# A change to a kernel

A Trainium2 kernel in raw Bass. Each change is traced through the code before it is run; then its result is given, and at the end why.

## The inputs

From the reference program:

~~~python
kernel_name = 'mk_adj_preln_d1_adj_r2_6f2ef9'
~~~

The reference program's inputs, by name, type and shape:

~~~text
x: float32 [16, 512, 384]
adj: float32 [16, 512, 512]
L0_gnn_Wl: float32 [2, 384, 384]
L0_gnn_bl: float32 [2, 384]
L0_gnn_Ws: float32 [2, 384, 384]
L0_gnn_bs: float32 [2, 384]
L0_gnn_Wr: float32 [2, 384, 384]
L0_gnn_br: float32 [2, 384]
L0_gnn_ln_w: float32 [2, 384]
L0_gnn_ln_b: float32 [2, 384]
~~~

## The kernel

This version passes the check below. Parts that the changes do not touch are left out, as marked.

~~~python
from contextlib import ExitStack
import concourse.bass as bass
from concourse import mybir
F32 = mybir.dt.float32
F32R = mybir.dt.float32r
# ... lines 6 to 12 stand in the diff
    assert pairs > 2
    TILES = n_rows // P
    KB = dim // P
    EXT = dim + 2
    LINE = 64
    HW_ROW = -(-EXT * 4 // LINE) * (LINE // 4)
    scale = 1.0 / float(dim) ** 0.5
    STEPS = 2 * layers
    assert (TILES, layers) == (4, 2)
# ... lines 22 to 30 stand in the diff
    SCORED = [slice(0, 3), slice(1, 4), slice(2, 4), slice(0, 4, 3)]
    OFF_BLOCKS = [slice(1, 3), slice(2, 4), slice(3, 4), slice(0, 1)]
# ... lines 33 to 35 left out
    EIGHT = (8, 8, 8, 8)
    FOUR = (4, 4, 4, 4)
    THREE = (3, 3, 3, 3)
    ONE = (1, 1, 1, 1)
    N_P = (12, 12, 12, 12)
    N_E = (0, 0, 4, 4)
    N_M = (0, 0, 1, 1)
    N_Z = (4, 4, 0, 0)
    N_HT = (0, 3, 3, 0)
# ... lines 45 to 47 left out
    LEAD_T = KB
    ctx = ExitStack()
    with ctx:
        def sb(name, shape, dt=F32):
            return ctx.enter_context(nc.sbuf_tensor(name, shape, dt))
        def sem(name):
            return ctx.enter_context(nc.semaphore(name))
        w_hi = sb("w_hi", [P, layers, KB, 3 * dim], F32R)
        w_lo = sb("w_lo", [P, layers, KB, 3 * dim], F32R)
        ht_hi = sb("ht_hi", [P, 2, KB, n_rows], F32R)
        ht_lo = sb("ht_lo", [P, 2, KB, n_rows], F32R)
        et_hi = sb("et_hi", [P, TILES, n_rows], F32R)
        et_lo = sb("et_lo", [P, TILES, n_rows], F32R)
        hw_hi = sb("hw_hi", [P, TILES, 2, HW_ROW], F32R)
        hw_lo = sb("hw_lo", [P, TILES, 2, dim], F32R)
        dg = sb("dg", [P, 2, 2, 2, P], F32R)
        e_sb = sb("e_sb", [P, TILES, n_rows])
        adj_sb = [sb(f"adj_{g}", [P, TILES, n_rows]) for g in "ab"]
        x_sb = [sb(f"x_{g}", [P, TILES, dim]) for g in "ab"]
        x_norm = sb("x_norm", [P, TILES, dim])
# ... lines 68 to 74 stand in the diff
        ident = sb("ident", [P, P])
        tri = sb("tri", [P, 2, P])
        diag_junk = sb("diag_junk", [P, TILES, P])
        hs = sb("hs", [P, TILES, EXT])
        minus_half = sb("minus_half", [P, TILES])
# ... lines 80 to 87 left out
        mv = sb("mv", [P, TILES, 2])
        var_eps = sb("var_eps", [P, TILES])
# ... lines 90 to 103 stand in the diff
        max_done = sem("max_done")
        exp_done = sem("exp_done")
# ... lines 106 to 111 left out
        p_freed = sem("p_freed")
# ... lines 113 to 116 left out
        t_ready = sem("t_ready")
# ... lines 118 to 120 left out
        hw_lo_done = sem("hw_lo_done")
        ht_f32_done = sem("ht_f32_done")
        ht_hi_done = sem("ht_hi_done")
        ht_lo_done = sem("ht_lo_done")
        x_stats_done = sem("x_stats_done")
        x_rstd_done = sem("x_rstd_done")
        x_shift_done = sem("x_shift_done")
        x_norm_act_done = sem("x_norm_act_done")
# ... lines 129 to 137 left out
        z_done = sem("z_done")
        centred = sem("centred")
        affine_done = sem("affine_done")
# ... lines 141 to 146 stand in the diff
        vec_loaded = sem("vec_loaded")
        col_loaded = sem("col_loaded")
# ... lines 149 to 151 left out
        w_lo1_done = sem("w_lo1_done")
# ... lines 153 to 155 left out
        XS = 2 * TILES + 1
        X_ACT = 2
        def at(it, s, count, per):
            return it * sum(per) + (sum(per[:s]) + count)
        def place(it, s, unit):
            return it * len(ALL_UNITS) + sum(len(ORDERS[r]) for r in range(s)) + ORDERS[s].index(unit)
        def bank(it, s, *unit):
            return rot_ps[place(it, s, unit) % ROT]
# ... lines 164 to 167 left out
                body(it, it == 0, it == pairs - 1)
        def blocks(columns, which):
# ... lines 170 to 180 stand in the diff
            def load_w(c):
                layer, kb = chunks[c]
                sp.dma_start(w_stages[c], w_t[layer, kb * P:(kb + 1) * P, :]).then_inc(w_loaded[c], 16)
            def load_bias(layer):
# ... lines 185 to 190 stand in the diff
                load_w(c)
# ... lines 192 to 223 stand in the diff
                    if not last:
                        sp.dma_start(x_sb[g][:, :, :], rows(x, it * 2 + (2 + g))).then_inc(x_loaded[g], 16)
            all_pairs(pair)
            sp.wait_ge(out_stored, 16 * (n_graphs * TILES + 1))
        @block.tensor
        def _(pe):
            def products(dst, pairs_of_operands, first=True, last=True):
                n = len(pairs_of_operands)
                for m, (a_hi, a_lo, b_hi, b_lo) in enumerate(pairs_of_operands):
                    pe.matmul(dst, a_hi, b_hi, start=first and m == 0, stop=False)
                    pe.matmul(dst[:, 0:b_lo.shape[1]], a_hi, b_lo, start=False, stop=False)
                    done = pe.matmul(dst, a_lo, b_hi, start=False, stop=last and m == n - 1)
                return done
            pe.wait_ge(zeros_done, 1)
            for _ in range(5):
                pe.matmul(rot_ps[0][:, :], diag_junk[:, 0, :], flat(diag_junk, 0, n_rows), start=True, stop=True)
            pe.wait_ge(consts, 8)
            pe.wait_ge(x_norm_dve_done, TILES - X_ACT)
            pe.wait_ge(x_norm_act_done, X_ACT)
            for db in range(KB):
                for t in range(TILES):
                    done = pe.transpose(rot_ps[(db - KB) % ROT][:, t * P:(t + 1) * P],
                                        x_norm[:, t, db * P:(db + 1) * P], ident[:, :])
                done.then_inc(t_ready, 1)
            def step(it, s, first, last):
                final = last and s == STEPS - 1
                cur, layer = s % 2, s // 2
                a_t = [ht_hi[:, cur], ht_lo[:, cur]]
                def wait_bank(*unit):
# ... lines 253 to 256 left out
                    if before[0] == "P":
                        pe.wait_ge(p_freed, at(turn, r, p_count(*before[1:]), N_P))
                    elif before[0] == "T":
                        pe.wait_ge(ht_lo_done, LEAD_T + at(turn, r, before[1] + 1, THREE))
                    else:
                        pe.wait_ge(m_copied, at(turn, r, 1, N_M))
                def scores(t):
                    pe.wait_ge(c_freed, at(it, s, t + 1, FOUR) - TILES)
                    lo, hi = t * P, (t + 1) * P
                    which = SCORED[t]
                    products(blocks(u_ps[t][:, :], which),
                             [(a_t[0][:, kb, lo:hi], a_t[1][:, kb, lo:hi],
                               blocks(a_t[0][:, kb, :], which), blocks(a_t[1][:, kb, :], which))
                              for kb in range(KB)]).then_inc(u_raw, 1)
                def project(t, n):
                    wait_bank("P", t, n)
                    lo, hi = t * P, (t + 1) * P
                    cols = slice(n * dim, (n + 1) * dim)
                    products(bank(it, s, "P", t, n)[:, 0:dim],
                             [(a_t[0][:, kb, lo:hi], a_t[1][:, kb, lo:hi],
                               w_hi[:, layer, kb, cols], w_lo[:, layer, kb, cols])
                              for kb in range(KB)]).then_inc(p_ready, 1)
                def mirror(t):
                    pe.wait_ge(off_copied, at(it, s, (4, 2, 3, 4)[t], N_OFF))
                    for column, source in MIRRORED[t]:
                        done = pe.transpose(u_ps[t][:, column * P:(column + 1) * P],
# ... lines 283 to 293 stand in the diff
                    wait_bank("M")
                    for t in range(TILES):
                        done = pe.transpose(bank(it, s, "M")[:, t * P:(t + 1) * P],
                                            neg_max[:, t:t + 1].to_broadcast([P, P]), ident[:, :])
                    done.then_inc(m_ready, 1)
                def attend(i):
                    dst = u_ps[i][:, 0:EXT]
                    lo, hi = i * P, (i + 1) * P
                    for m, j in enumerate(j for j in range(TILES) if j != i):
                        if i == 0:
                            pe.wait_ge(et_lo_done, at(it, s, j + 1, FOUR))
                            pe.wait_ge(hw_lo_done, at(it, s, 2 * j + 2, EIGHT))
                        n = int(j < i)
                        products(dst, [(et_hi[:, j, lo:hi], et_lo[:, j, lo:hi],
                                        hw_hi[:, j, n, 0:EXT], hw_lo[:, j, n, :])], first=m == 0, last=False)
                    pe.wait_ge(dg_done, at(it, s, 2 * (i + 1), N_DG))
                    products(dst, [(dg[:, i % 2, 0, n, :], dg[:, i % 2, 1, n, :],
                                    hw_hi[:, i, n, 0:EXT], hw_lo[:, i, n, :])
                                   for n in range(2)], first=False).then_inc(c_ready, 1)
                def first_scores():
                    for kb in range(KB):
                        pe.wait_ge(ht_lo_done, kb + 1)
                        for t in range(TILES):
                            lo, hi, which = t * P, (t + 1) * P, SCORED[t]
                            done = products(blocks(u_ps[t][:, :], which),
                                            [(a_t[0][:, kb, lo:hi], a_t[1][:, kb, lo:hi],
                                              blocks(a_t[0][:, kb, :], which), blocks(a_t[1][:, kb, :], which))],
                                            first=kb == 0, last=kb == KB - 1)
                            if kb == KB - 1:
                                done.then_inc(u_raw, 1)
                if first and s == 0:
                    first_scores()
                else:
                    pe.wait_ge(ht_lo_done, LEAD_T + at(it, s, 0, THREE))
                    for t in range(TILES):
                        scores(t)
                if first and s == 0:
                    pe.wait_ge(w_lo0_done, KB)
                if first and s == 2:
                    pe.wait_ge(w_lo1_done, KB)
# ... lines 334 to 337 left out
                for what in ORDERS[s][2:]:
                    if what[0] == "P":
# ... lines 340 to 370 stand in the diff
                act.activation(ht_hi[:, 0, db, :], rot_ps[(db - KB) % ROT][:, :], ACT.Relu).then_inc(ht_hi_done, 1)
            for c in range(1, KB):
                round_w(c)
            def step(it, s, first, last):
                final = last and s == STEPS - 1
                layer = s // 2
                def copy_off(t):
# ... lines 378 to 380 left out
                    act.activation(u_off[:, OFF_AT[t] * P:OFF_AT[t] * P + width],
                                   u_ps[t][:, first_block * P:first_block * P + width],
                                   ACT.Copy).then_inc(off_copied, 1)
                def exp(t):
                    if layer == 0:
                        act.wait_ge(u_full, at(it, s, MIRROR_ORDER.index(t) + 1, FOUR))
                        act.activation(u_ps[t][:, :], u_ps[t][:, :], ACT.Exp, scale=scale,
# ... lines 388 to 391 left out
                def row_sum(t):
                    act.wait_ge(max_done, at(it, s, t + 1, N_E))
                    act.activation(e_sb[:, t, :], u_ps[t][:, :], ACT.Exp, bias=neg_max[:, t:t + 1],
                                   scale=scale, accum_out=z_sum[:, s % 2, t:t + 1]).then_inc(row_sum_done, 1)
                def copy_max():
                    act.wait_ge(m_ready, at(it, s, 1, N_M))
                    act.activation(m_rows, bank(it, s, "M")[:, :], ACT.Copy).then_inc(m_copied, 1)
                def round_proj(t):
                    for n in range(2):
                        act.wait_ge(p_freed, at(it, s, p_count(t, n), N_P))
                        act.activation(hw_hi[:, t, n, 0:dim], proj[:, t % 2, n, :], ACT.Copy).then_inc(hw_hi_done, 1)
                def round_e(i):
                    act.wait_ge(masked, at(it, s, i + 1, FOUR))
                    act.activation(et_hi[:, i, :], e_sb[:, i, :], ACT.Copy).then_inc(et_hi_done, 1)
                def normalise(before):
                    act.wait_ge(shift_done, at(it, before, 1, N_SHIFT))
                    if before == 0:
                        act.wait_ge(out_stored, it * 128 + 16)
# ... lines 410 to 421 stand in the diff
                                   scale=gamma_t[:, db:db + 1]).then_inc(ht_f32_done, 1)
                    act.wait_ge(ht_f32_done, at(it, s, db + 1, N_HT))
                    act.activation(ht_hi[:, parity, db, :], ht_f32[:, db, :], ACT.Copy).then_inc(ht_hi_done, 1)
# ... lines 425 to 428 left out
                if layer == 0:
# ... lines 430 to 434 left out
                    round_e(0)
                    round_e(1)
# ... lines 437 to 444 stand in the diff
                    round_proj(0)
                    copy_max()
                    exp(0)
                    exp(1)
                    round_proj(1)
                    exp(2)
# ... lines 451 to 474 stand in the diff
                    round_w(KB + 2)
            all_pairs(lambda it, first, last: [step(it, s, first, last) for s in range(STEPS)])
        @block.vector
# ... lines 478 to 505 stand in the diff
                                         in1=ht_hi[:, 0, db, :].bitcast(F32), op0=ALU.max,
                                         op1=ALU.subtract).then_inc(ht_lo_done, 1)
            for c in range(1, KB):
                dve.wait_ge(w_hi_done, c + 1)
                dve.tensor_tensor(w_lo[:, 0, c, :], w_stages[c], w_hi[:, 0, c, :].bitcast(F32),
                                  ALU.subtract).then_inc(w_lo0_done, 1)
            dve.wait_ge(w_lo0_done, KB)
            dve.wait_ge(zeros_done, 1)
            dve.wait_ge(consts, 6)
# ... lines 515 to 522 stand in the diff
                                      accum_out=neg_max[:, t:t + 1]).then_inc(max_done, 1)
                def mask(t):
# ... lines 525 to 527 left out
                    dve.tensor_tensor(e_sb[:, t, :], u_ps[t][:, :], adj_sb[g][:, t, :],
                                      ALU.mult).then_inc(masked, 1)
                def e_low(i):
                    dve.wait_ge(et_hi_done, at(it, s, i + 1, FOUR))
                    dve.tensor_tensor(et_lo[:, i, :], e_sb[:, i, :], et_hi[:, i, :].bitcast(F32),
                                      ALU.subtract).then_inc(et_lo_done, 1)
                def shift_scores(t):
# ... lines 535 to 537 left out
                    dve.scalar_tensor_tensor(out=u_ps[t][:, :], in0=u_ps[t][:, :], scalar=scale, in1=m_rows,
                                             op0=ALU.mult, op1=ALU.add).then_inc(shifted, 1)
                def diagonal(t):
                    dve.wait_ge(masked, at(it, s, t + 1, FOUR))
                    dve.scalar_tensor_tensor(out=diag_junk[:, t, :], in0=e_sb[:, t, t * P:(t + 1) * P],
                                             scalar=1.0, in1=ident[:, :], op0=ALU.mult, op1=ALU.mult,
                                             accum_out=e_diag[:, t:t + 1]).then_inc(diag_done, 1)
                def evacuate(t, n):
                    if first and s in (0, 2) and (t, n) == (0, 0):
                        dve.wait_ge(bias_loaded[layer], 48)
                    dve.wait_ge(p_ready, at(it, s, p_count(t, n), N_P))
                    if n == 2:
                        if t == 0 and s in (1, 2):
                            dve.wait_ge(z_done, at(it, s, 0, N_Z))
                        dst = hs[:, t, 0:dim]
                    else:
                        if t >= 2:
                            dve.wait_ge(hw_lo_done, at(it, s, 2 * t + (n - 3), EIGHT))
                        dst = proj[:, t % 2, n, :]
                    dve.tensor_tensor(dst, bank(it, s, "P", t, n)[:, 0:dim], bias[:, layer, n, :],
                                      ALU.add).then_inc(p_freed, 1)
                def h_low(db):
# ... lines 560 to 571 stand in the diff
                    dve.wait_ge(den_done, at(it, s, nth, ONE))
                    dve.scalar_tensor_tensor(out=den_eps[:, cols], in0=den[:, cols], scalar=1e-12,
                                             in1=den[:, cols], op0=ALU.mult, op1=ALU.mult).then_inc(den_eps_done, 1)
                def variance(cols, nth, aggregated):
                    dve.wait_ge(den_eps_done, at(it, s, nth, ONE))
                    dve.wait_ge(aggr_done, at(it, s, aggregated, FOUR))
                    dve.tensor_tensor(var_eps[:, cols], mv[:, cols, 1], den_eps[:, cols], ALU.add).then_inc(var_done, 1)
                def centre(i):
                    if i == 0 and s == 3:
                        dve.wait_ge(out_stored, it * 128 + 16 * (1 + TILES))
                    if i == 0 and first and s == 2:
                        dve.wait_ge(vec_loaded, 32)
                    dve.scalar_tensor_tensor(out=z[:, i, :], in0=hs[:, i, 0:dim], scalar=mv[:, i, 0:1],
                                             in1=gamma[:, :], op0=ALU.subtract,
                                             op1=ALU.mult).then_inc(centred, 1)
                def affine(t):
                    dve.wait_ge(centred, at(it, s, t + 1, N_E))
                    dve.scalar_tensor_tensor(out=z[:, t, :], in0=z[:, t, :], scalar=rstd[:, t:t + 1],
                                             in1=beta[:, :], op0=ALU.mult,
                                             op1=ALU.add).then_inc(affine_done, 1)
                def add_x(t):
                    if t == 0:
                        dve.wait_ge(x_loaded[g], it * 16 + 16)
                    dve.wait_ge(affine_done, at(it, s, t + 1, N_E))
                    dve.scalar_tensor_tensor(out=z[:, t, :], in0=z[:, t, :], scalar=0.0,
                                             in1=x_sb[g][:, t, :], op0=ALU.max,
                                             op1=ALU.add).then_inc(final_done, 1)
# ... lines 599 to 604 stand in the diff
                    dve.wait_ge(c_ready, at(it, s, i + 1, FOUR))
                    dve.scalar_tensor_tensor(out=hs[:, i, 0:dim + 1], in0=hs[:, i, 0:dim + 1],
                                             scalar=e_diag[:, i:i + 1], in1=u_ps[i][:, 0:dim + 1], op0=ALU.mult,
                                             op1=ALU.add).then_inc(c_freed, 1)
                    if i > 0 and not final:
                        aggregate(i - 1)
                    dve.wait_ge(c_freed, at(it, s, i + 1, FOUR))
# ... lines 612 to 617 stand in the diff
                    evacuate(0, 1)
                    mask(1)
                    mask(2)
                    evacuate(1, 0)
# ... lines 622 to 641 stand in the diff
                        row_max(t)
                    evacuate(0, 1)
                    evacuate(1, 0)
                    evacuate(1, 1)
                    shift_scores(0)
                    shift_scores(1)
                    evacuate(2, 0)
                    shift_scores(2)
                    shift_scores(3)
                    mask(0)
# ... lines 652 to 671 stand in the diff
                    evacuate(1, 2)
                    evacuate(2, 2)
                    e_low(3)
# ... lines 675 to 686 stand in the diff
                        dve.wait_ge(stats_done, at(it, s, i + 1, FOUR))
                        aggregate(i)
# ... lines 689 to 698 left out
                for i in range(TILES):
                    finish(i)
# ... lines 701 to 718 stand in the diff
                                             op0=ALU.mult, op1=ALU.mult).then_inc(shift_done, 1)
                    return
# ... lines 721 to 723 left out
                for t in range(TILES):
                    affine(t)
# ... lines 726 to 733 stand in the diff
            pool.memset(ident[:, :], 0.0).then_inc(consts, 1)
            pool.memset(tri[:, :, :], 1.0).then_inc(consts, 1)
            pool.memset(minus_half[:, :], -0.5).then_inc(consts, 1)
            pool.wait_ge(consts, 3)
            pool.affine_select(out=ident[:, :], in_=ident[:, :], compare_op=ALU.not_equal, fill=1.0,
                               base=0, pattern=[[-1, P]], channel_multiplier=1).then_inc(consts, 1)
            pool.affine_select(out=tri[:, 0, :], in_=tri[:, 0, :], compare_op=ALU.is_gt, fill=0.0,
                               base=0, pattern=[[-1, P]], channel_multiplier=1).then_inc(consts, 1)
# ... lines 742 to 753 stand in the diff
            def split_w(c):
                pool.wait_ge(w_hi_done, c + 1)
                pool.tensor_tensor(w_lo[:, 1, c - KB, :], w_stages[c], w_hi[:, 1, c - KB, :].bitcast(F32),
                                   ALU.subtract).then_inc(w_lo1_done, 1)
            def step(it, s, first, last):
                final = last and s == STEPS - 1
                def set_ones():
                    pool.memset(hs[:, :, dim:EXT], 1.0).then_inc(ones_done, 1)
                def proj_low(t):
                    for n in range(2):
                        pool.wait_ge(hw_hi_done, at(it, s, 2 * t + (n + 1), EIGHT))
                        pool.tensor_tensor(hw_lo[:, t, n, :], proj[:, t % 2, n, :],
                                           hw_hi[:, t, n, 0:dim].bitcast(F32), ALU.subtract).then_inc(hw_lo_done, 1)
                def triangles(i):
                    if i >= 2:
                        pool.wait_ge(c_ready, at(it, s, i - 1, FOUR))
                    for part, src in enumerate((et_hi, et_lo)):
# ... lines 771 to 774 left out
                        block_t = src[:, i, i * P:(i + 1) * P].bitcast(F32)
                        pool.tensor_tensor(dg[:, i % 2, part, :, :], block_t.unsqueeze(1).to_broadcast([P, 2, P]),
                                           tri[:, :, :], ALU.mult).then_inc(dg_done, 1)
                def rstd_of(cols, nth):
                    pool.wait_ge(var_done, at(it, s, nth, ONE))
                    pool.tensor_tensor(rstd[:, cols], var_eps[:, cols], minus_half[:, cols],
# ... lines 781 to 795 stand in the diff
                    proj_low(3)
                    triangles(0)
                    triangles(1)
                if first and s == 1:
                    split_w(KB + 1)
                def close_tile(i):
                    cols = slice(i, i + 1)
                    pool.wait_ge(c_freed, at(it, s, i + 1, FOUR))
                    pool.tensor_scalar(den[:, cols], z_sum[:, s % 2, cols], 1e-10, hs[:, i, dim:dim + 1],
                                       ALU.mult, ALU.add).then_inc(den_done, 1)
                    pool.wait_ge(den_done, at(it, s, i + 1, ONE))
                    pool.tensor_scalar(den_eps[:, cols], den[:, cols], 1e-12, den[:, cols],
                                       ALU.mult, ALU.mult).then_inc(den_eps_done, 1)
                    pool.wait_ge(den_eps_done, at(it, s, i + 1, ONE))
                    pool.wait_ge(aggr_done, at(it, s, i + 1, FOUR))
                    pool.tensor_tensor(var_eps[:, cols], mv[:, cols, 1], den_eps[:, cols], ALU.add).then_inc(var_done, 1)
                    rstd_of(cols, i + 1)
                if final:
# ... lines 814 to 821 left out
                if first and s == 0:
                    split_w(KB)
# ... lines 824 to 831 stand in the diff
    import concourse.bacc as bacc
# ... lines 833 to 839 stand in the diff
        "ln_w0_t": np.transpose(np.reshape(L0_gnn_ln_w[0], (-1, P))),
        "ln_b0_t": np.transpose(np.reshape(L0_gnn_ln_b[0], (-1, P))),
    }
    arrays, args = {}, {}
    for name, value in data.items():
        a = np.ascontiguousarray(value)
        arrays[f"{name}_dram"] = a
        args[name] = nc.dram_tensor(f"{name}_dram", a.shape, mybir.dt.from_np(a.dtype), kind="ExternalInput").ap()
    args["out"] = nc.dram_tensor("out_dram", x.shape, F32, kind="ExternalOutput").ap()
    build_digcn(nc, **args)
    result = run_bass_kernel_spmd(nc, [arrays], core_ids=[0])
    return result.results[0]["out_dram"]
~~~

## The check

Each version is built for the chip and then run in the instruction-level simulator with its race detector on. The run must end, and the outputs must be finite and agree with the reference within bounds. A version can fail by a data race, a semaphore race, a deadlock, NaN or inf, wrong values, a read of memory that it has not written, or a refusal by the build. The simulator fills memory that was never written with NaN and refuses most reads of bytes that still belong to an earlier tile.

## Change 1, to the kernel above

~~~diff
--- before.py
+++ after.py
@@ -6,7 +6,7 @@
 ALU = mybir.AluOpType
 ACT = mybir.ActivationFunctionType
 P = 128
-def build_digcn(nc, x, adj_t, w_t, bl, bs, br, ln_w, ln_b, ln_w0_t, ln_b0_t, out):
+def build_digcn(nc, x, x_t, adj_t, w_t, bl, bs, br, ln_w, ln_b, ln_w0_t, ln_b0_t, out):
     n_graphs, n_rows, dim = x.shape
     layers = w_t.shape[0]
     pairs = n_graphs // 2
@@ -22,9 +22,9 @@
     PROJ = [(t, n) for t in range(TILES) for n in range(2)]
     SELF = [(t, 2) for t in range(TILES)]
     TURN = [("T", db) for db in range(KB)]
-    UNITS_0 = [("P", *p) for p in PROJ + SELF] + TURN
-    UNITS_1 = [("P", *p) for p in PROJ[:4]] + [("M",)] + [("P", *p) for p in PROJ[4:] + SELF] + TURN
-    ORDERS = [UNITS_0, UNITS_0, UNITS_1, UNITS_1]
+    UNITS_0 = [("P", *p) for p in PROJ + SELF]
+    UNITS_1 = [("P", *p) for p in PROJ[:4]] + [("M",)] + [("P", *p) for p in PROJ[4:] + SELF]
+    ORDERS = [UNITS_0, UNITS_0 + TURN, UNITS_1 + TURN, UNITS_1]
     P_ORDER = PROJ + SELF
     ROT = 4
     ALL_UNITS = [(s, u) for s in range(STEPS) for u in ORDERS[s]]
@@ -68,7 +68,7 @@
         z = sb("z", [P, TILES, dim])
         proj = sb("proj", [P, 2, 2, dim])
         u_off = sb("u_off", [P, 6 * P])
-        w_stage = sb("w_stage", [P, 3 * dim])
+        xt_sb = sb("xt_sb", [P, KB, n_rows])
         bias = sb("bias", [P, layers, 3, dim])
         gamma = sb("gamma", [P, dim])
         beta = sb("beta", [P, dim])
@@ -90,14 +90,16 @@
         rstd = sb("rstd", [P, TILES])
         shift = sb("shift", [P, TILES])
         x_stats = sb("x_stats", [P, TILES, 6])
-        x_mv = sb("x_mv", [P, TILES, 2])
+        x_mv = sb("x_mv", [P, 2, 2, TILES])
         x_var_eps = sb("x_var_eps", [P, TILES])
-        x_rstd = sb("x_rstd", [P, TILES])
         x_shift = sb("x_shift", [P, TILES])
         u_ps = [ctx.enter_context(nc.psum_tensor(f"u_ps{t}", [P, n_rows], F32)) for t in range(TILES)]
         rot_ps = [ctx.enter_context(nc.psum_tensor(f"rot_ps{t}", [P, n_rows], F32)) for t in range(ROT)]
+        rows_dram = nc.dram_tensor("rows_dram", [2, 2 * n_rows], F32, kind="Internal").ap()
+        mean_b = x_norm[:, :, :].rearrange("p t n -> p (t n)")[:, 0:n_rows]
+        rstd_b = x_norm[:, :, :].rearrange("p t n -> p (t n)")[:, n_rows:2 * n_rows]
         m_rows = u_off[:, 0:n_rows]
-        ht_f32 = x_norm[:, :, :].rearrange("p t n -> p (t n)").rearrange("p (k n) -> p k n", n=n_rows)
+        ht_f32 = proj[:, :, :, :].rearrange("p a b d -> p (a b d)").rearrange("p (k n) -> p k n", n=n_rows)
         u_raw = sem("u_raw")
         u_full = sem("u_full")
         off_copied = sem("off_copied")
@@ -141,6 +143,11 @@
         final_done = sem("final_done")
         x_first = [sem(f"x_first_{t}") for t in range(TILES)]
         x_norm_loaded = sem("x_norm_loaded")
+        x_rows_stored = [sem(f"x_rows_stored_{g}") for g in "ab"]
+        x_rows_spread = sem("x_rows_spread")
+        xt_loaded = sem("xt_loaded")
+        xt_centred = sem("xt_centred")
+        xt_scaled = sem("xt_scaled")
         x_loaded = [sem(f"x_loaded_{g}") for g in "ab"]
         adj_loaded = [sem(f"adj_loaded_{g}") for g in "ab"]
         bias_loaded = [sem(f"bias_loaded_{layer}") for layer in range(layers)]
@@ -170,11 +177,12 @@
             return columns.rearrange("p (b c) -> p b c", c=P)[:, which, :]
         def rows(dram, graph):
             return dram[graph].rearrange("(t p) n -> p t n", p=P)
+        def stat_rows(dram, graph):
+            return dram[graph].rearrange("(p t) n -> p t n", t=TILES)
         def flat(tile, lo, hi):
             return tile[:, :, :].rearrange("p t n -> p (t n)")[:, lo:hi]
         chunks = [(layer, kb) for layer in range(layers) for kb in range(KB)]
-        w_stages = [flat(e_sb, 0, 3 * dim), flat(z, 0, 3 * dim), w_stage[:, :]]
-        w_stages += [w_stage[:, :]] * KB
+        w_stages = [flat(e_sb, 0, 3 * dim), flat(z, 0, 3 * dim)] + [flat(x_sb[1], 0, 3 * dim)] * (1 + KB)
         block = ctx.enter_context(nc.Block())
         @block.sync
         def _(sp):
@@ -185,6 +193,18 @@
                 for n, vec in enumerate((bl, br, bs)):
                     sp.dma_start(bias[:, layer, n, :],
                                  vec[layer:layer + 1, :].to_broadcast([P, dim])).then_inc(bias_loaded[layer], 16)
+            def load_stat_rows(graph):
+                sp.dma_start(x_norm[:, :, :], stat_rows(x, graph)).then_inc(x_norm_loaded, 16)
+            def load_xt(graph):
+                sp.dma_start(xt_sb[:, :, :], x_t[graph].rearrange("(k p) n -> p k n", p=P)).then_inc(xt_loaded, 16)
+            def store_x_rows(graph):
+                sp.wait_ge(x_rstd_done, graph + 1)
+                sp.dma_start(rows_dram[graph % 2].rearrange("(q p t) -> p q t", q=2, t=TILES),
+                             x_mv[:, graph % 2, :, :]).then_inc(x_rows_stored[graph % 2], 16)
+            def spread_x_rows(graph):
+                sp.wait_ge(x_rows_stored[graph % 2], 16 * ((graph + 1) // 2))
+                sp.dma_start(flat(x_norm, 0, 2 * n_rows),
+                             rows_dram[graph % 2:graph % 2 + 1, :].to_broadcast([P, 2 * n_rows])).then_inc(x_rows_spread, 16)
             for t in range(0, TILES, 2):
                 sp.dma_start(x_norm[:, t, :], rows(x, 0)[:, t, :]).then_inc(x_first[t], 16)
             for c in range(KB):
@@ -192,32 +212,51 @@
             load_bias(0)
             sp.dma_start(adj_sb[0][:, :, :], rows(adj_t, 0)).then_inc(adj_loaded[0], 16)
             sp.wait_ge(t_ready, KB)
-            sp.dma_start(x_norm[:, :, :], rows(x, 1)).then_inc(x_norm_loaded, 16)
+            load_stat_rows(1)
+            load_xt(1)
             sp.dma_start(gamma_t[:, :], ln_w0_t[:, :]).then_inc(col_loaded, 16)
             sp.dma_start(beta_t[:, :], ln_b0_t[:, :]).then_inc(col_loaded, 16)
             sp.dma_start(adj_sb[1][:, :, :], rows(adj_t, 1)).then_inc(adj_loaded[1], 16)
             load_bias(1)
             sp.dma_start(gamma[:, :], ln_w[1:2, :].to_broadcast([P, dim])).then_inc(vec_loaded, 16)
             sp.dma_start(beta[:, :], ln_b[1:2, :].to_broadcast([P, dim])).then_inc(vec_loaded, 16)
-            for g in range(2):
-                sp.dma_start(x_sb[g][:, :, :], rows(x, g)).then_inc(x_loaded[g], 16)
+            sp.dma_start(x_sb[0][:, :, :], rows(x, 0)).then_inc(x_loaded[0], 16)
             sp.wait_ge(w_lo0_done, KB)
             load_w(KB)
+            store_x_rows(1)
+            spread_x_rows(1)
             def pair(it, first, last):
+                next_a, next_b = it * 2 + 2, it * 2 + 3
+                if not last:
+                    sp.wait_ge(xt_scaled, KB * (next_a - 1))
+                    load_stat_rows(next_a)
+                    sp.wait_ge(ht_lo_done, LEAD_T + at(it, 0, KB, THREE))
+                    load_xt(next_a)
                 if first:
-                    for c in range(1, KB):
-                        sp.wait_ge(w_lo1_done, c)
-                        load_w(KB + c)
+                    sp.wait_ge(w_lo1_done, 1)
+                    load_w(KB + 1)
+                if not last:
+                    sp.wait_ge(x_stats_done, next_a * XS + TILES)
+                    load_stat_rows(next_b)
+                    store_x_rows(next_a)
+                    store_x_rows(next_b)
+                    spread_x_rows(next_a)
+                if first:
+                    sp.wait_ge(w_lo1_done, 2)
+                    load_w(KB + 2)
+                    sp.wait_ge(w_lo1_done, KB)
+                    sp.dma_start(x_sb[1][:, :, :], rows(x, 1)).then_inc(x_loaded[1], 16)
                 for g in range(2):
                     s = 2 + g
                     if not last:
                         sp.wait_ge(masked, at(it, s, TILES, FOUR))
                         sp.dma_start(adj_sb[g][:, :, :], rows(adj_t, it * 2 + (2 + g))).then_inc(adj_loaded[g], 16)
                         if g == 0:
+                            sp.wait_ge(xt_scaled, KB * next_a)
+                            spread_x_rows(next_b)
+                        else:
                             sp.wait_ge(ht_lo_done, LEAD_T + at(it, s, KB, THREE))
-                        else:
-                            sp.wait_ge(t_ready, LEAD_T + at(it, s, KB, THREE))
-                        sp.dma_start(x_norm[:, :, :], rows(x, it * 2 + (2 + g))).then_inc(x_norm_loaded, 16)
+                            load_xt(next_b)
                     for t in range(TILES):
                         sp.wait_ge(final_done, it * (2 * TILES) + (TILES * g + t + 1))
                         sp.dma_start(rows(out, it * 2 + g)[:, t, :], z[:, t, :]).then_inc(out_stored, 16)
@@ -283,11 +322,10 @@
                                             u_off[:, source * P:(source + 1) * P], ident[:, :])
                     done.then_inc(u_full, 1)
                 def turn_h(db):
-                    src = z if s in (1, 2) else x_norm
                     wait_bank("T", db)
                     for t in range(TILES):
                         done = pe.transpose(bank(it, s, "T", db)[:, t * P:(t + 1) * P],
-                                            src[:, t, db * P:(db + 1) * P], ident[:, :])
+                                            z[:, t, db * P:(db + 1) * P], ident[:, :])
                     done.then_inc(t_ready, 1)
                 def spread_max():
                     pe.wait_ge(max_done, at(it, s, TILES, N_E))
@@ -340,31 +378,27 @@
                         project(*what[1:])
                     elif what[0] == "M":
                         spread_max()
-                    elif not final:
+                    else:
                         if what[1] == 0:
-                            if s in (1, 2):
-                                pe.wait_ge(z_done, at(it, s, 0, N_Z))
-                            else:
-                                nth = it * 2 + (2 if s == 0 else 3)
-                                pe.wait_ge(x_norm_act_done, X_ACT + TILES * (nth - 1))
+                            pe.wait_ge(z_done, at(it, s, 0, N_Z))
                         turn_h(what[1])
                 for i in range(TILES):
                     attend(i)
             all_pairs(lambda it, first, last: [step(it, s, first, last) for s in range(STEPS)])
         @block.scalar
         def _(act):
-            def x_normalise(count, tiles):
-                act.wait_ge(x_shift_done, count)
-                for t in tiles:
+            def x_normalise_first():
+                act.wait_ge(x_shift_done, 1)
+                for t in range(X_ACT):
                     act.activation(x_norm[:, t, :], x_norm[:, t, :], ACT.Identity, bias=x_shift[:, t:t + 1],
-                                   scale=x_rstd[:, t:t + 1]).then_inc(x_norm_act_done, 1)
+                                   scale=x_mv[:, 0, 1, t:t + 1]).then_inc(x_norm_act_done, 1)
             def round_w(c):
                 layer, kb = chunks[c]
                 act.wait_ge(w_loaded[c], 16)
                 act.activation(w_hi[:, layer, kb, :], w_stages[c], ACT.Copy).then_inc(w_hi_done, 1)
             for t in range(1, TILES, 2):
                 act.dma_start(x_norm[:, t, :], rows(x, 0)[:, t, :]).then_inc(x_first[t], 16)
-            x_normalise(1, range(X_ACT))
+            x_normalise_first()
             round_w(0)
             for db in range(KB):
                 act.wait_ge(t_ready, db + 1)
@@ -410,12 +444,15 @@
                     for t in range(TILES):
                         act.activation(z[:, t, :], hs[:, t, 0:dim], ACT.Identity, bias=shift[:, t:t + 1],
                                        scale=rstd[:, t:t + 1]).then_inc(z_done, 1)
+                def round_x(db):
+                    graph = it * 2 + (1 if s == 0 else 2)
+                    act.wait_ge(xt_scaled, KB * (graph - 1) + (db + 1))
+                    act.activation(ht_hi[:, 1 - s % 2, db, :], xt_sb[:, db, :], ACT.Copy).then_inc(ht_hi_done, 1)
                 def round_h(db):
-                    act.wait_ge(t_ready, LEAD_T + at(it, s, db + 1, THREE))
+                    act.wait_ge(t_ready, LEAD_T + at(it, s, db + 1, N_HT))
                     src, parity = bank(it, s, "T", db)[:, :], 1 - s % 2
-                    if s in (0, 3):
-                        act.activation(ht_hi[:, parity, db, :], src, ACT.Relu).then_inc(ht_hi_done, 1)
-                        return
+                    if db == 0:
+                        act.wait_ge(hw_lo_done, at(it, s, 2 * TILES, EIGHT))
                     if first and s == 1 and db == 0:
                         act.wait_ge(col_loaded, 32)
                     act.activation(ht_f32[:, db, :], src, ACT.Relu, bias=beta_t[:, db:db + 1],
@@ -437,8 +474,6 @@
                     round_proj(1)
                     round_e(2)
                     round_e(3)
-                    if s == 0 and not first:
-                        x_normalise(it * 2 + 2, range(0, 2))
                 else:
                     for t in range(TILES):
                         row_sum(t)
@@ -451,24 +486,16 @@
                     round_e(0)
                     exp(3)
                     round_e(1)
-                    if s == STEPS - 1 and not last:
-                        x_normalise(it * 2 + 3, range(0, 2))
                 if first and s == 1:
                     round_w(KB + 1)
                 round_proj(2)
                 if layer == 1:
                     round_e(2)
                     round_e(3)
-                if s == 0 and not first:
-                    x_normalise(it * 2 + 2, range(2, TILES))
-                elif s == STEPS - 1 and not last:
-                    x_normalise(it * 2 + 3, range(2, TILES))
                 round_proj(3)
-                if first and s == 0:
-                    x_normalise(2, range(TILES))
                 if not final:
                     for db in range(KB):
-                        round_h(db)
+                        round_h(db) if s in (1, 2) else round_x(db)
                 if first and s == 0:
                     round_w(KB)
                 if first and s == 1:
@@ -478,28 +505,29 @@
         def _(dve):
             def x_statistics(t):
                 dve.bn_stats(x_stats[:, t, :], x_norm[:, t, :]).then_inc(x_stats_done, 1)
-            def x_variance(count):
+            def x_variance(graph):
+                dve.wait_ge(x_stats_done, graph * XS + TILES)
                 for t in range(TILES):
-                    dve.bn_aggr(x_mv[:, t, :], x_stats[:, t, :]).then_inc(x_stats_done, 1)
-                dve.wait_ge(x_stats_done, (count - 1) * XS + 2 * TILES)
-                dve.tensor_scalar(x_var_eps[:, :], x_mv[:, :, 1], 1e-5, None, ALU.add).then_inc(x_stats_done, 1)
-            def x_shift_of(count):
-                dve.wait_ge(x_rstd_done, count)
-                dve.scalar_tensor_tensor(out=x_shift[:, :], in0=x_mv[:, :, 0], scalar=-1.0, in1=x_rstd[:, :],
+                    dve.bn_aggr(x_mv[:, graph % 2, :, t], x_stats[:, t, :]).then_inc(x_stats_done, 1)
+                dve.wait_ge(x_stats_done, graph * XS + 2 * TILES)
+                if graph > 0:
+                    dve.wait_ge(x_rstd_done, graph)
+                dve.tensor_scalar(x_var_eps[:, :], x_mv[:, graph % 2, 1, :], 1e-5, None,
+                                  ALU.add).then_inc(x_stats_done, 1)
+            def x_normalise_first():
+                dve.wait_ge(x_rstd_done, 1)
+                dve.scalar_tensor_tensor(out=x_shift[:, :], in0=x_mv[:, 0, 0, :], scalar=-1.0, in1=x_mv[:, 0, 1, :],
                                          op0=ALU.mult, op1=ALU.mult).then_inc(x_shift_done, 1)
-            def x_normalise_rest():
+                dve.wait_ge(x_shift_done, 1)
                 for t in range(X_ACT, TILES):
-                    dve.tensor_scalar(x_norm[:, t, :], x_norm[:, t, :], x_rstd[:, t:t + 1], x_shift[:, t:t + 1],
+                    dve.tensor_scalar(x_norm[:, t, :], x_norm[:, t, :], x_mv[:, 0, 1, t:t + 1], x_shift[:, t:t + 1],
                                       ALU.mult, ALU.add).then_inc(x_norm_dve_done, 1)
             dve.memset(diag_junk[:, :, :], 0.0).then_inc(zeros_done, 1)
             for t in range(TILES):
                 dve.wait_ge(x_first[t], 16)
                 x_statistics(t)
-            dve.wait_ge(x_stats_done, TILES)
-            x_variance(1)
-            x_shift_of(1)
-            dve.wait_ge(x_shift_done, 1)
-            x_normalise_rest()
+            x_variance(0)
+            x_normalise_first()
             for db in range(KB):
                 dve.wait_ge(ht_hi_done, db + 1)
                 dve.scalar_tensor_tensor(out=ht_lo[:, 0, db, :], in0=rot_ps[(db - KB) % ROT][:, :], scalar=0.0,
@@ -515,8 +543,16 @@
             def step(it, s, first, last):
                 final = last and s == STEPS - 1
                 g, layer = s % 2, s // 2
-                early = first and s == 0
-                ahead = None if last else {2: it * 2 + 3, 3: it * 2 + 4}.get(s)
+                next_a, next_b = it * 2 + 2, it * 2 + 3
+                def x_stats_of(graph, tiles):
+                    if tiles[0] == 0:
+                        dve.wait_ge(x_norm_loaded, 16 * graph)
+                    for t in tiles:
+                        x_statistics(t)
+                def x_scale(graph, db):
+                    dve.wait_ge(xt_centred, KB * (graph - 1) + (db + 1))
+                    dve.scalar_tensor_tensor(out=xt_sb[:, db, :], in0=xt_sb[:, db, :], scalar=0.0, in1=rstd_b,
+                                             op0=ALU.max, op1=ALU.mult).then_inc(xt_scaled, 1)
                 def row_max(t):
                     dve.wait_ge(u_full, at(it, s, MIRROR_ORDER.index(t) + 1, FOUR))
                     dve.tensor_scalar(e_sb[:, t, :], u_ps[t][:, :], -scale, None, ALU.mult, ALU.min,
@@ -560,12 +596,9 @@
                     dve.wait_ge(ht_hi_done, LEAD_T + at(it, s, db + 1, THREE))
                     parity = 1 - s % 2
                     hi = ht_hi[:, parity, db, :].bitcast(F32)
-                    if s in (0, 3):
-                        dve.scalar_tensor_tensor(out=ht_lo[:, parity, db, :], in0=bank(it, s, "T", db)[:, :], scalar=0.0,
-                                                 in1=hi, op0=ALU.max, op1=ALU.subtract).then_inc(ht_lo_done, 1)
-                    else:
-                        dve.tensor_tensor(ht_lo[:, parity, db, :], ht_f32[:, db, :], hi,
-                                          ALU.subtract).then_inc(ht_lo_done, 1)
+                    src = ht_f32 if s in (1, 2) else xt_sb
+                    dve.tensor_tensor(ht_lo[:, parity, db, :], src[:, db, :], hi,
+                                      ALU.subtract).then_inc(ht_lo_done, 1)
                 def denominator(cols, nth):
                     dve.scalar_tensor_tensor(out=den[:, cols], in0=z_sum[:, s % 2, cols], scalar=1e-10,
                                              in1=hs[:, cols, dim], op0=ALU.mult, op1=ALU.add).then_inc(den_done, 1)
@@ -599,6 +632,7 @@
                 def finish(i):
                     if i == 0:
                         dve.wait_ge(diag_done, at(it, s, TILES, FOUR))
+                        dve.wait_ge(p_freed, at(it, s, 3 * TILES, N_P))
                         dve.wait_ge(ones_done, at(it, s, 1, ONE))
                     else:
                         dve.wait_ge(stats_done, at(it, s, i, FOUR))
@@ -612,6 +646,12 @@
                     dve.bn_stats(stats[:, i, :], hs[:, i, 0:dim]).then_inc(stats_done, 1)
                 def aggregate(i):
                     dve.bn_aggr(mv[:, i, :], stats[:, i, :]).then_inc(aggr_done, 1)
+                if first and s == 0:
+                    x_stats_of(1, range(TILES))
+                    x_variance(1)
+                if s == 1 and not last:
+                    x_stats_of(next_a, range(TILES))
+                    x_variance(next_a)
                 if layer == 0:
                     evacuate(0, 0)
                     mask(0)
@@ -622,20 +662,25 @@
                     mask(3)
                     e_low(0)
                     evacuate(1, 1)
+                    if s == 1 and not last:
+                        x_stats_of(next_b, range(0, 2))
                     e_low(1)
                     e_low(2)
                     evacuate(2, 0)
-                    if early:
-                        dve.wait_ge(x_norm_loaded, 16)
-                        x_statistics(0)
+                    if s == 1 and not last:
+                        x_stats_of(next_b, range(2, TILES))
                     e_low(3)
+                    if s == 1 and not last:
+                        x_variance(next_b)
                     diagonal(0)
                     evacuate(2, 1)
-                    if early:
-                        x_statistics(1)
                     diagonal(1)
                     diagonal(2)
                     diagonal(3)
+                    evacuate(3, 0)
+                    evacuate(3, 1)
+                    for t in range(TILES):
+                        evacuate(t, 2)
                 else:
                     evacuate(0, 0)
                     for t in range(TILES):
@@ -652,20 +697,10 @@
                     evacuate(2, 1)
                     mask(1)
                     mask(2)
-                if early:
-                    x_statistics(2)
-                    x_statistics(3)
-                    dve.wait_ge(x_stats_done, XS + TILES)
-                evacuate(3, 0)
-                if early:
-                    x_variance(2)
-                if layer == 1:
+                    evacuate(3, 0)
                     mask(3)
                     e_low(0)
-                evacuate(3, 1)
-                if early:
-                    x_shift_of(2)
-                if layer == 1:
+                    evacuate(3, 1)
                     e_low(1)
                     evacuate(0, 2)
                     e_low(2)
@@ -675,12 +710,12 @@
                     evacuate(3, 2)
                     for t in range(TILES):
                         diagonal(t)
-                else:
-                    for t in range(TILES):
-                        evacuate(t, 2)
-                if not final:
+                if s in (1, 2):
                     for db in range(KB):
                         h_low(db)
+                if s == 0:
+                    for db in range(KB):
+                        x_scale(next_a - 1, db)
                 if final:
                     for i in range(TILES):
                         finish(i)
@@ -701,18 +736,16 @@
                     if layer == 1 and 0 < i < TILES - 1:
                         dve.wait_ge(aggr_done, at(it, s, i, FOUR))
                         centre(i - 1)
-                    if ahead is not None and i in (1, 2):
-                        if i == 1:
-                            dve.wait_ge(x_norm_loaded, (ahead - 1) * 16)
-                        x_statistics(2 * i - 2)
-                        x_statistics(2 * i - 1)
+                    if s in (0, 3) and i < 2:
+                        for db in ((0,), (1, 2))[i]:
+                            h_low(db)
+                    if s == 2 and not last and i in (1, 2):
+                        for db in ((0, 1), (2,))[i - 1]:
+                            x_scale(next_a, db)
                 dve.wait_ge(stats_done, at(it, s, TILES, FOUR))
                 denominator(slice(0, TILES), 1)
                 aggregate(TILES - 1)
                 variance(slice(0, TILES), 1, TILES)
-                if ahead is not None:
-                    dve.wait_ge(x_stats_done, (ahead - 1) * XS + TILES)
-                    x_variance(ahead)
                 if layer == 0:
                     dve.wait_ge(rstd_done, at(it, s, 1, ONE))
                     dve.scalar_tensor_tensor(out=shift[:, :], in0=mv[:, :, 0], scalar=-1.0, in1=rstd[:, :],
@@ -726,8 +759,6 @@
                     if t > 0:
                         add_x(t - 1)
                 add_x(TILES - 1)
-                if ahead is not None:
-                    x_shift_of(ahead)
             all_pairs(lambda it, first, last: [step(it, s, first, last) for s in range(STEPS)])
         @block.gpsimd
         def _(pool):
@@ -742,12 +773,18 @@
             pool.affine_select(out=tri[:, 1, :], in_=tri[:, 1, :], compare_op=ALU.is_gt, fill=0.0,
                                base=0, pattern=[[1, P]], channel_multiplier=-1).then_inc(consts, 1)
             pool.memset(rstd[:, :], 0.0).then_inc(out_stored, 16)
-            def x_rstd_of(count):
-                pool.wait_ge(x_stats_done, count * XS)
-                pool.tensor_tensor(x_rstd[:, :], x_var_eps[:, :], minus_half[:, :], ALU.pow).then_inc(x_rstd_done, 1)
+            def x_rstd_of(graph):
+                pool.wait_ge(x_stats_done, (graph + 1) * XS)
+                pool.tensor_tensor(x_mv[:, graph % 2, 1, :], x_var_eps[:, :], minus_half[:, :],
+                                   ALU.pow).then_inc(x_rstd_done, 1)
+            def x_centre(graph):
+                pool.wait_ge(xt_loaded, 16 * graph)
+                pool.wait_ge(x_rows_spread, 16 * graph)
+                for db in range(KB):
+                    pool.tensor_tensor(xt_sb[:, db, :], xt_sb[:, db, :], mean_b, ALU.subtract).then_inc(xt_centred, 1)
             pool.memset(hw_hi[:, :, :, dim:dim + 1].bitcast(F32), 1.0).then_inc(consts, 1)
             pool.memset(hw_hi[:, :, :, dim + 1:EXT].bitcast(F32), 0.0).then_inc(consts, 1)
-            x_rstd_of(1)
+            x_rstd_of(0)
             pool.wait_ge(w_hi_done, 1)
             pool.tensor_tensor(w_lo[:, 0, 0, :], w_stages[0], w_hi[:, 0, 0, :].bitcast(F32),
                                ALU.subtract).then_inc(w_lo0_done, 1)
@@ -781,15 +818,23 @@
                                        ALU.pow).then_inc(rstd_done, 1)
                 if not (first and s == 0):
                     pool.wait_ge(den_done, at(it, s, 0, ONE))
+                if first and s == 0:
+                    x_rstd_of(1)
+                if s == 1 and not last:
+                    x_rstd_of(it * 2 + 2)
                 proj_low(0)
                 set_ones()
                 proj_low(1)
+                if s == 0:
+                    x_centre(it * 2 + 1)
+                if s == 2 and not last:
+                    x_centre(it * 2 + 2)
                 if s < 2:
                     triangles(0)
                     proj_low(2)
-                    if first and s == 0:
-                        x_rstd_of(2)
                     triangles(1)
+                    if s == 1 and not last:
+                        x_rstd_of(it * 2 + 3)
                     proj_low(3)
                 else:
                     proj_low(2)
@@ -824,8 +869,6 @@
                 if first and s == 1:
                     split_w(KB + 2)
                 rstd_of(slice(0, TILES), 1)
-                if s >= 2 and not last:
-                    x_rstd_of(it * 2 + (s + 1))
             all_pairs(lambda it, first, last: [step(it, s, first, last) for s in range(STEPS)])
 def kernel(x, adj, L0_gnn_Wl, L0_gnn_bl, L0_gnn_Ws, L0_gnn_bs, L0_gnn_Wr, L0_gnn_br, L0_gnn_ln_w, L0_gnn_ln_b):
     import numpy as np
@@ -833,7 +876,7 @@
     from concourse.bass_utils import run_bass_kernel_spmd
     nc = bacc.Bacc("TRN2", target_bir_lowering=False, num_devices=1)
     data = {
-        "x": x, "adj_t": np.transpose(adj, (0, 2, 1)),
+        "x": x, "x_t": np.transpose(x, (0, 2, 1)), "adj_t": np.transpose(adj, (0, 2, 1)),
         "w_t": np.transpose(np.concatenate((L0_gnn_Wl, L0_gnn_Wr, L0_gnn_Ws), axis=1), (0, 2, 1)),
         "bl": L0_gnn_bl, "bs": L0_gnn_bs, "br": L0_gnn_br,
         "ln_w": L0_gnn_ln_w, "ln_b": L0_gnn_ln_b,
~~~

### Trace

1. The hunks, in order.
 - Signature: new DRAM input `x_t`.
 - `ORDERS`: `TURN` kept only for s=1,2; the `rot_ps` rotation changes.
 - Buffers: `w_stage` becomes `xt_sb`; `x_mv` becomes [P,2,2,TILES]; `x_rstd` goes; `rows_dram`, `mean_b`, `rstd_b` are new; `ht_f32` now aliases `proj`.
 - Semaphores: `x_rows_stored[2]`, `x_rows_spread`, `xt_loaded`, `xt_centred`, `xt_scaled`.
 - Staging: chunks 2 to 5 of w use `x_sb[1]`.
 - Sync: stat rows, `x_t`, row store and broadcast loads.
 - PE: `turn_h` reads only `z`.
 - ACT: `round_x`; `round_h` waits on `hw_lo_done`; the later `x_normalise` calls go.
 - DVE: per-graph statistics, `x_scale`, moved `h_low`, an extra `p_freed` wait in `finish`.
 - Pool: `x_rstd_of` into `x_mv`, `x_centre`.
 - Host: `x_t` is the transpose.

2. Space. KB=3 from `N_HT`, so dim=384 and n_rows=512. Bytes per partition: w 55296, ht 24576, et 16384, hw_hi 12800 (`HW_ROW`=400), hw_lo 12288, dg 4096, e_sb 8192, adj 16384, x_sb 12288, x_norm, z, proj and xt_sb 24576, u_off 3072, bias 9216, gamma and beta 3072, ident, tri and diag_junk 3584, hs 6176. The sum is 212000. The small tensors, a few declared on left-out lines, come to about 504, or 704 rounded to 32 bytes. That gives about 212704 against 208 KiB = 212992, the usable size the Trainium skill's SBUF page gives as approximate. It fits narrowly; a coarser rounding would not, and that remains a small risk.

3. Layout. `"(p t) n -> p t n"` puts row 4p+t at partition p, slot t. The store `"(q p t) -> p q t"` sends q=0 (mean) to offset 4p+t and q=1 (rstd) to 512+4p+t. The spread fills x_norm 0:1024, so `mean_b[n]` and `rstd_b[n]` match column n of `xt_sb`. `x_scale` gives max(x-mean,0)*rstd, equal to relu of the normalised value since rstd>0. The 1024 elements fit in the 1536 of x_norm.

4. `x_mv` in place. `bn_aggr` writes `x_mv[:, g, :, t]`, two elements at stride 4. `x_var_eps` reads q=1 and brings `x_stats_done` to 9, 18, 27. Pool waits `(graph + 1) * XS` before overwriting q=1. `x_var_eps` reuse: DVE waits `x_rstd_done >= graph`, so the previous power has read it. Graph 3 overwrites half 1, whose reader is the store of graph 1. That store precedes spread(1), then x_centre(1), then the `xt_centred` wait DVE took in s=0. Closed.

5. Prelude of sync. `load_stat_rows(1)` follows `t_ready` KB, so the transposes have read x_norm. `store_x_rows(1)` waits `x_rstd_done` 2, met by Pool's `x_rstd_of(1)` before `proj_low(0)`, fed by DVE at the head of step 0. `spread_x_rows(1)` waits 16*((1+1)//2)=16. No cycle: DVE needs only `x_norm_loaded` 16, issued before sync's `w_lo0_done` wait, and that wait is met before DVE's steps.

6. Pair 0: next_a=2, next_b=3. The wait `xt_scaled` 3 frees x_norm; load 2 brings `x_norm_loaded` to 32. `ht_lo_done` 6 frees xt_sb; `xt_loaded` goes to 32. After `x_stats_done` 2*9+4=22, load 3 may overwrite x_norm. Stores wait `x_rstd_done` 3 and 4; the second implies graph 3's bn_stats are finished, so spread(2) may overwrite x_norm. `x_rows_stored`: graph 2 gives 3//2=1, 16; graph 3 gives 2, 32. In g=0 the wait `xt_scaled` 6 precedes spread(3); in g=1 the wait `ht_lo_done` 15 precedes load_xt(3). Pair 1 starts with `xt_scaled` 9, which is graph 3. The last pair's graph 2it+1 was prefetched by the pair before. Is rows_dram overwritten during a spread? Its previous spread was consumed through `xt_scaled`. Each count on these DMA semaphores is observed before the next DMA on it is issued, as the DMA page asks.

7. Cycle in s=1? DVE: variance(2), stats(3) tiles, e_low(3), variance(3), then evacuate(2,1). Pool: x_rstd_of(2), proj_low(0,1), triangles(0), proj_low(2), triangles(1), x_rstd_of(3), proj_low(3). proj_low(2) needs evacuate(2,1), which needs variance(3), which needs `x_rstd_done` 3, made at the head of Pool's step. Sync reaches load 3 after `w_lo1_done` 1, from `split_w(KB)` in s=0. ACT's `round_w(KB+1)` has its load issued already. Its `round_w(KB+2)` comes at the end of s=1, after x_rstd_of(3) and `split_w(KB+1)` can finish. No cycle.

8. `x_sb[1]` as stage. Chunk 2 is read until `w_lo0_done` KB; chunks 3, 4, 5 are separated by `w_lo1_done` 1 and 2. Pool's split waits `w_hi_done`, so ACT's read is over as well. x_sb[1] proper loads after `w_lo1_done` KB and `add_x` waits `x_loaded[1]`. Closed.

9. Does `round_x` overwrite `ht_hi` that PE still reads? It no longer waits for PE's turn. In step s it writes parity 1-s%2, last read by PE in step s-1. `round_x` follows `round_proj(3)`, whose `p_freed` wait goes through `p_ready` of step s. PE matmuls complete in program order, so step s-1's reads are finished. `h_low` follows through `ht_hi_done`. Closed by `act.wait_ge(p_freed, ...)`.

10. `ht_f32` over proj. ACT waits `hw_lo_done` at 2*TILES, so Pool's proj reads are finished. Its own proj reads precede those through `hw_hi_done`. The next evacuate into proj follows `h_low` on DVE, which waited `ht_hi_done`, hence ACT's read. In s=0 and s=3 proj is not aliased by anything live.

11. Banks. Units number 12, 15, 16, 13, total 56, a multiple of 4. The list formerly ended in T units. It now ends in P units. Could the first projects overwrite rot_ps[1..3] while DVE reads them? `first_scores` waits `ht_lo_done` 1, 2, 3 before any project. Closed. The lookup lines of `wait_bank` are left out, but their P and T branches have consistent counts: a unit that takes over a T unit's bank waits on `h_low` of s=1 or 2, run before `finish`.

12. `t_ready`: lead 3, then 3 each in s=1 and 2; `N_HT` sums to 6, and `round_h` uses it. z: `turn_h` waits `z_done` 4 then 8 in pair 0. Later overwrites of z follow `round_h` or `h_low`, which imply the transposes. x_scale(2) in s=2 waits on x_centre(2), whose loads sync issued before its g=0 waits.

13. `finish` before `h_low` in s=0 and s=3: hs self rows are covered by the added `p_freed` wait at 12. `final` returns before the later loop, and s=3 final has no `round_x`. New operands are SBUF tensor_tensor on Pool and a three-dimensional DMA; DRAM and SBUF sides agree in shape.

14. Weighing. No fault follows from the printed lines. The riskiest new access is `round_x` writing `ht_hi` without a PE turn wait, closed by the `p_freed` wait in `round_proj(3)`. The residual risks are the few hundred bytes of SBUF room and the strided `bn_aggr` output. The forecast is a pass.

Verdict before the run: it passes the check (chance of passing: 82 in 100).

### Result

The version passed the check. It also gave the right result on a Trainium2 chip.

## Why change 1 passed

A near version failed with a semaphore race:

~~~text
SemaphoreRace: SP (I-92) waits for semaphore $146 x_rows_stored >= 32, which can be met by SP (I-88) (incremented it to 32) and also by SP (I-90) (incremented it to 48): on hardware the wait may pass after either.
~~~

From that version to this one:

~~~diff
--- before.py
+++ after.py
@@ -144,5 +144,5 @@
         x_first = [sem(f"x_first_{t}") for t in range(TILES)]
         x_norm_loaded = sem("x_norm_loaded")
-        x_rows_stored = sem("x_rows_stored")
+        x_rows_stored = [sem(f"x_rows_stored_{g}") for g in "ab"]
         x_rows_spread = sem("x_rows_spread")
         xt_loaded = sem("xt_loaded")
@@ -201,7 +201,7 @@
                 sp.wait_ge(x_rstd_done, graph + 1)
                 sp.dma_start(rows_dram[graph % 2].rearrange("(q p t) -> p q t", q=2, t=TILES),
-                             x_mv[:, graph % 2, :, :]).then_inc(x_rows_stored, 16)
+                             x_mv[:, graph % 2, :, :]).then_inc(x_rows_stored[graph % 2], 16)
             def spread_x_rows(graph):
-                sp.wait_ge(x_rows_stored, 16 * graph)
+                sp.wait_ge(x_rows_stored[graph % 2], 16 * ((graph + 1) // 2))
                 sp.dma_start(flat(x_norm, 0, 2 * n_rows),
                              rows_dram[graph % 2:graph % 2 + 1, :].to_broadcast([P, 2 * n_rows])).then_inc(x_rows_spread, 16)
~~~

The easiest place to break is the group `store_x_rows(next_a)`, `store_x_rows(next_b)`, `spread_x_rows(next_a)`. Two row stores are issued before the first is waited for. The line that keeps this right is `.then_inc(x_rows_stored[graph % 2], 16)`, paired with the wait `16 * ((graph + 1) // 2)`.

Graphs 1 and 3 raise the odd semaphore to 16 and 32. Graph 2 alone raises the even one to 16. Of the stores issued before it, the store of graph 3 shares its semaphore only with that of graph 1, which `spread_x_rows(1)` has already waited for. Graph 4 likewise follows the wait for graph 2.

The near version used one semaphore and `16 * graph`. Graph 1 gave 16, and the stores of graphs 2 and 3 carried it to 32 and 48, matching the message's I-88 and I-90. I-92, waiting for 32, is then the spread of graph 2.

The deciding rule is in the message: a wait must not be met by either of two unordered increments. The DMA page supplies the chip side: engines finish independently, so early completions of the later DMA can fill the count while the earlier data has not all landed. The spread could then broadcast stale rows. Stale rows from the near version on a chip: not run.

The trace in hindsight. The forecast was right. Step 6 decided it: it recounted 16 for graph 2 and 32 for graph 3, and noted that each count is observed before the next DMA on that semaphore is issued. Step 14 ranked `round_x` as riskiest, although the near version broke at the row stores. Step 2's total of small tensors rests partly on left-out declarations, and step 11 rests on the left-out lookup in `wait_bank`. The pass settles the doubts about SBUF room and the strided `bn_aggr` output for this build; the chip run gave the right result too.

To carry over. When a change issues two DMAs before waiting for the first, check that they do not increment the same semaphore unless the wait is for their full total, as with `bias_loaded` at 48, and recount each split semaphore's wait over only the DMAs that feed it.
